# A change to a kernel

A Trainium2 kernel in raw Bass. Each change is traced through the code before it is run; then its result is given, and at the end why.

## The inputs

From the reference program:

~~~python
kernel_name = 'mk_audio_tower_d1_tok_audfeat512_r4_da5b27'
~~~

The reference program's inputs, by name, type and shape:

~~~text
x: float32 [32, 750, 128]
L0_tok_W: float32 [2048, 128]
L0_tok_b: float32 [128]
L0_tok_gamma: float32 [128]
L0_tok_beta: float32 [128]
L0_attn_gamma: float32 [128]
L0_attn_w_qkv: float32 [128, 1536]
L0_attn_b_qkv: float32 [1536]
L0_attn_w_a: float32 [128, 512]
L0_attn_b_a: float32 [512]
L0_attn_w_out: float32 [512, 128]
L0_attn_b_out: float32 [128]
L0_ffn_router_w: float32 [16, 128]
L0_ffn_router_b: float32 [16]
L0_ffn_w1: float32 [16, 512, 128]
L0_ffn_b1: float32 [16, 512]
L0_ffn_w2: float32 [16, 128, 512]
L0_ffn_b2: float32 [16, 128]
~~~

## The kernel

This version passes the check below. Parts that the changes do not touch are left out, as marked.

~~~python
from contextlib import ExitStack
import concourse.bass as bass
from concourse import mybir
F32 = mybir.dt.float32
F32R = mybir.dt.float32r
U32 = mybir.dt.uint32
I32 = mybir.dt.int32
ALU = mybir.AluOpType
ACT = mybir.ActivationFunctionType
AX_X = mybir.AxisListType.X
BATCH, SEQ, D = 32, 750, 128
TOKEN_SIZE, STRIDE = 16, 8
WIN = (SEQ - TOKEN_SIZE) // STRIDE + 1
CELLS = WIN + TOKEN_SIZE // STRIDE - 1
HALVES = TOKEN_SIZE // STRIDE
HEADS, DH = 8, 64
INNER = HEADS * DH
CHUNKS = INNER // 128
EXPERTS, FF = 16, 512
FFC = FF // 128
TOKENS = BATCH * WIN
GB = 4
GROUPS = BATCH // GB
GT = GB * WIN
BLOCK = 128
CAP = TOKENS + BLOCK
CAP += -CAP % BLOCK
BLOCKS = (2 * TOKENS + EXPERTS * (BLOCK - 1)) // BLOCK
# ... lines 29 to 31 left out
EPS = 1e-5
LOG_CAP = 87.3
SCALE = DH ** -0.5
# ... lines 35 to 41 stand in the diff
ROWS_COLS = 0
for _name, _n in (("gamma", D), ("beta", D), ("b_out", D), ("b_v", INNER), ("router_b", GB * EXPERTS)):
    ROWS[_name] = (ROWS_COLS, _n)
    ROWS_COLS += _n
COLS = {}
COLS_COLS = 0
for _name, _n in (("tok_b", 1), ("attn_gamma", 1), ("b_q", CHUNKS), ("b_k", CHUNKS), ("b_a", CHUNKS),
                  ("b1", EXPERTS * FFC), ("router_w", EXPERTS)):
# ... lines 50 to 55 left out
def at(n, size=1):
    return bass.ds(n, size) if not isinstance(n, int) else slice(n, n + size)
def build(nc, x, tok_w, proj_w, out_w, w1, w2, b2, consts, rows, cols, block_nos, out):
    ctx = ExitStack()
    phase_1 = ExitStack()
    phase_2 = ExitStack()
    phase_3 = ExitStack()
    def sb(name, shape, dt=F32, stack=ctx):
        return stack.enter_context(nc.sbuf_tensor(name, shape, dt))
    def sem(name):
        return ctx.enter_context(nc.semaphore(name))
    with ctx:
# ... lines 68 to 70 left out
        def const_of(name, p=128):
            a, n = CONST[name]
            return const[0:p, a:a + n]
        def row_of(name):
            a, n = ROWS[name]
            return row[:, a:a + n]
# ... lines 77 to 84 left out
        h_all = sb("h_all", [WIN, BATCH * D])
        pad = sb("pad", [128, ROW])
        running = sb("running", [WIN, GB + 1, EXPERTS])
# ... lines 88 to 117 left out
        log_growth = sb("log_growth", [128, GB, WIN + 1], stack=phase_2)
        log_sum = sb("log_sum", [128, GB, WIN + 1], stack=phase_2)
        a_cum = [sb(f"a_cum{u}", [128, GB, WIN], stack=phase_2) for u in range(2)]
        a_inv = [sb(f"a_inv{u}", [128, GB, WIN], stack=phase_2) for u in range(2)]
        kb = [sb(f"kb{u}", [128, GT], stack=phase_2) for u in range(2)]
        qT = [sb(f"qT{u}", [128, GT], stack=phase_2) for u in range(2)]
        kT = [sb(f"kT{u}", [128, GT], stack=phase_2) for u in range(2)]
        attnT = [sb(f"attnT{u}", [WIN, 2, GT], stack=phase_2) for u in range(2)]
        xv_hi = [sb(f"xv_hi{u}", [128, GT], F32R, phase_2) for u in range(2)]
        xv_lo = [sb(f"xv_lo{u}", [128, GT], F32R, phase_2) for u in range(2)]
        v = [sb(f"v{u}", [WIN, GB, INNER], stack=phase_2) for u in range(2)]
        oT = [sb(f"oT{c}", [128, GT], stack=phase_2) for c in range(CHUNKS)]
        stat3 = sb("stat3", [WIN, GB, 6], stack=phase_2)
# ... lines 131 to 136 stand in the diff
        top_logit = sb("top_logit", [WIN, GB], stack=phase_2)
        shifted = sb("shifted", [WIN, GB, EXPERTS], stack=phase_2)
        expd = sb("expd", [WIN, GB, EXPERTS], stack=phase_2)
        exp_sum = sb("exp_sum", [WIN, GB], stack=phase_2)
        exp_rec = sb("exp_rec", [WIN, GB], stack=phase_2)
        probs = sb("probs", [WIN, GB, EXPERTS], stack=phase_2)
        top8 = sb("top8", [WIN, GB, 8], stack=phase_2)
        top8_at = sb("top8_at", [WIN, GB, 8], U32, phase_2)
        top8_atf = sb("top8_atf", [WIN, GB, 8], stack=phase_2)
        chosen = sb("chosen", [WIN, 2, GB, EXPERTS], stack=phase_2)
        both = sb("both", [WIN, GB, EXPERTS], stack=phase_2)
# ... lines 148 to 153 stand in the diff
        n_int = sb("n_int", [1, EXPERTS], I32, phase_3)
        tail_at = sb("tail_at", [1, EXPERTS], I32, phase_3)
        tail_f = sb("tail_f", [1, EXPERTS], stack=phase_3)
# ... lines 157 to 179 left out
        bank = [ctx.enter_context(nc.psum_tensor(f"bank{i}", [128, 512], F32)) for i in range(8)]
# ... lines 181 to 184 left out
        const_in = sem("const_in")
# ... lines 186 to 195 left out
        placed_done = sem("placed_done")
# ... lines 197 to 209 left out
        t2_done = sem("t2_done")
        a_done = sem("a_done")
        e_done = sem("e_done")
# ... lines 213 to 234 stand in the diff
        w1_done = sem("w1_done")
        hidden_ps = sem("hidden_ps")
        hidden_done = sem("hidden_done")
# ... lines 238 to 247 left out
        clip_done = sem("clip_done")
        scan_done = sem("scan_done")
        cum_done = sem("cum_done")
# ... lines 251 to 256 stand in the diff
        pad_done = sem("pad_done")
        running_done = sem("running_done")
        stat1_done = sem("stat1_done")
# ... lines 260 to 262 left out
        mv2_done = sem("mv2_done")
        base2_done = sem("base2_done")
        root2_done = sem("root2_done")
        length_done = sem("length_done")
        guarded_done = sem("guarded_done")
        inverse_done = sem("inverse_done")
        scale2_done = sem("scale2_done")
        hb_done = sem("hb_done")
# ... lines 271 to 278 stand in the diff
        probs_done = sem("probs_done")
        top8_done = sem("top8_done")
        top8_at_done = sem("top8_at_done")
# ... lines 282 to 291 stand in the diff
        nb_f_done = sem("nb_f_done")
        nb_end_done = sem("nb_end_done")
        past_done = sem("past_done")
# ... lines 295 to 299 left out
        blk_q_done = sem("blk_q_done")
        blk_t_done = sem("blk_t_done")
        yg_done = sem("yg_done")
# ... lines 303 to 309 stand in the diff
        xv_in = (xv_in0, xv_in1)
        xb_in = [sem(f"xb_in{u}") for u in range(SLOTS)]
        y_out = [sem(f"y_out{u}") for u in range(SLOTS)]
        y_in = [sem(f"y_in{k}") for k in range(OUT_STEPS)]
# ... lines 314 to 320 stand in the diff
        b1_all = col[:, COLS["b1"][0]:COLS["b1"][0] + EXPERTS * FFC]
        router_w = col[:, COLS["router_w"][0]:COLS["router_w"][0] + EXPERTS]
        def by_row(a):
            return a.rearrange("p (b d) -> p b d", b=GB)
        def each_row(name):
            return row_of(name).unsqueeze(1).to_broadcast([WIN, GB, D])
# ... lines 327 to 363 left out
        def has_group(role, lag):
            return 0 <= role - lag < GROUPS
        def has_unit(role, c, lag):
            return 0 <= CHUNKS * role + c - lag < CHUNKS * GROUPS
# ... lines 368 to 435 left out
        def _(pe):
# ... lines 437 to 442 left out
            def step(g, u, role):
                def windows(t, r, half):
                    return t[:].rearrange("p (r b n) -> p r b n", r=STRIDE, b=GB)[:, r, :, half:half + WIN]
                def main(r0, r1):
                    for r in range(r0, r1):
                        for half in range(HALVES):
                            w = slice((half * STRIDE + r) * D, (half * STRIDE + r + 1) * D)
                            mm = split_matmul(bank[u][:, 0:GT], tw_hi[:, w], tw_lo[:, w], windows(x_hi[u], r, half),
# ... lines 451 to 459 left out
                if has_group(role, 1):
# ... lines 461 to 463 left out
                    for b in range(GB):
                        mm = pe.transpose(bank[2][0:WIN, b * D:(b + 1) * D], geluT[1 - u][:, b * WIN:(b + 1) * WIN], ident)
                    mm.then_inc(t1_done, 1)
                if has_group(role, 0):
                    main(2, 5)
                if has_group(role, 3):
                    pe.wait_ge(xs_done, g - 2)
                    for b in range(GB):
                        mm = pe.transpose(bank[3][:, b * WIN:(b + 1) * WIN], xs[1 - u][:, b * D:(b + 1) * D], ident_w)
                    mm.then_inc(t2_done, 1)
# ... lines 474 to 479 left out
            def project_a(g, c):
                project(bank[0], 3 * INNER + c * 128, g).then_inc(a_done, 1)
            def project_v(u, b):
# ... lines 483 to 486 left out
                pe.matmul(bank[5][0:WIN, :], xv_hi[u][:, t], pw_lo[:, w], start=False, stop=True).then_inc(v_done, 1)
# ... lines 488 to 496 left out
                project_v(0, 1)
            def unit(g, u, role, c):
                n = g * CHUNKS + c
# ... lines 500 to 517 stand in the diff
                    if has_unit(role, c, 2):
                        pe.wait_ge(attn_done, n * 2 - 2)
                    for hd in range(2):
                        f = slice(hd * DH, (hd + 1) * DH)
                        for b in range(GB):
                            t = slice(b * WIN, (b + 1) * WIN)
# ... lines 524 to 543 stand in the diff
                        pe.wait_ge(oT_done, n - 2)
                    if c == 2:
                        pe.wait_ge(vT_done, (g + 1) * GB)
                    w = u if c >= 2 else 1 - u
                    for hd in range(2):
                        h0 = (2 * ((c + 2) % CHUNKS) + hd) * DH
                        for b in range(GB):
                            t = slice(b * WIN, (b + 1) * WIN)
                            mm = pe.matmul(bank[2][hd * DH:(hd + 1) * DH, t], v[w][:, b, h0:h0 + DH],
# ... lines 553 to 567 stand in the diff
                        for k in range(CHUNKS):
                            mm = pe.matmul(bank[3][0:WIN, b * D:(b + 1) * D], oT[k][:, b * WIN:(b + 1) * WIN],
                                           ow[:, k * D:(k + 1) * D], start=k == 0, stop=k == CHUNKS - 1)
                    mm.then_inc(proj_done, 1)
            tokenizer_and_attention(pe, step, start, unit)
            def turn_block(j, slot):
                pe.transpose(bank[slot % 2][:, 0:BLOCK], xb[slot][:, 0:D], ident).then_inc(xT_ps, 1)
# ... lines 575 to 577 left out
            def block_step(j, slot, role):
# ... lines 579 to 584 left out
                if has_block(role, 0):
                    pe.wait_ge(xT_done, j + 1)
                    pe.wait_ge(w1_done, j + 1)
                    for f in range(FFC):
                        mm = pe.matmul(bank[4 + slot % 2][:, f * BLOCK:(f + 1) * BLOCK], w1_blk[slot % 2][:, f * 128:(f + 1) * 128],
                                       xbT[slot % 2][:], start=True, stop=True)
                    mm.then_inc(hidden_ps, 1)
                if has_block(role, 1):
# ... lines 593 to 597 left out
                    for f in range(FFC):
                        mm = pe.matmul(bank[6 + p][:, 0:D], hT[p][:, f, :], w2_all[:, bass.ds(e * FF + f * D, D)],
                                       start=f == 0, stop=f == FFC - 1)
                    mm.then_inc(y_ps, 1)
            expert_steps(pe, block_step)
        @block.scalar
        def _(act):
            act.preload_act_table_set("gelu_and_others")
            def split_hi(g, u):
                act.activation(x_hi[u][:], x_raw[u][:], ACT.Copy).then_inc(hi_done, 1)
            act.wait_ge(tw_in, 16)
            act.activation(tw_hi[:], tw_raw[:], ACT.Copy).then_inc(tw_hi_done, 1)
# ... lines 610 to 616 left out
            def step(g, u, role):
                if has_group(role, 1):
# ... lines 619 to 621 left out
                    act.activation(geluT[1 - u][:], bank[1 - u][:, 0:GT], ACT.Gelu, bias=col_of("tok_b")).then_inc(gelu_done, 1)
# ... lines 623 to 625 left out
                if has_group(role, 1):
# ... lines 627 to 629 left out
                    for b in range(GB):
                        ins = act.activation(normed[1 - u][:, b * D:(b + 1) * D], bank[2][0:WIN, b * D:(b + 1) * D], ACT.Identity,
                                             bias=shift1[:, b:b + 1], scale=rstd1[:, b:b + 1])
                    ins.then_inc(normed_done, 1)
                if has_group(role, 3):
                    act.wait_ge(t2_done, g - 2)
                    act.activation(xsT_hi[:, at((g - 3) * GT, GT)], bank[3][:, 0:GT], ACT.Copy).then_inc(xsT_hi_done, 1)
            def exp_minus_a(c, k, reused):
# ... lines 638 to 640 left out
                act.activation(growth[c % 2][:], bank[0][:, 0:GT], ACT.Exp, bias=neg_b_a[:, c:c + 1], scale=-1.0).then_inc(e_done, 1)
# ... lines 642 to 647 left out
            def cumulate(c, k, reused):
                act.wait_ge(scan_done, k + 1)
                if reused:
                    act.wait_ge(qT_done, k - 1)
                    act.wait_ge(kT_done, k - 1)
                act.activation(a_cum[c % 2][:], log_sum[:, :, 1:WIN + 1], ACT.Exp, scale=-1.0).then_inc(cum_done, 1)
                act.activation(a_inv[c % 2][:], log_sum[:, :, 1:WIN + 1], ACT.Exp).then_inc(inv_done, 1)
            def start():
                act.preload_act_table_set("natural_log_exp_and_others")
                act.wait_ge(main_done, GROUPS)
# ... lines 658 to 662 left out
                cumulate(0, 0, False)
            def unit(g, u, role, c):
# ... lines 665 to 670 stand in the diff
                        act.wait_ge(proj_done, g)
                    act.activation(oT[(c + 1) % CHUNKS][:], bank[2][:, 0:GT], ACT.Copy).then_inc(oT_done, 1)
                if has_unit(role, c, -2):
                    exp_minus_a((c + 2) % CHUNKS, n + 2, True)
                if has_unit(role, c, -1):
                    cumulate((c + 1) % CHUNKS, n + 1, has_unit(role, c, 1))
                if has_unit(role, c, 0):
                    act.wait_ge(k_done, n + 1)
                    if has_unit(role, c, 2):
# ... lines 680 to 685 stand in the diff
                if c == 3 and has_group(role, 2):
                    act.wait_ge(shifted_done, g - 1)
                    act.activation(expd[:], shifted[:], ACT.Exp).then_inc(exp_done, 1)
# ... lines 689 to 691 left out
            def block_step(j, slot, role):
                if has_block(role, 0):
                    p = slot % 2
                    e = act.value_load(blk_expert[0:1, at(j)], min_val=0, max_val=EXPERTS - 1)
                    act.wait_ge(hidden_ps, j + 1)
                    for f in range(FFC):
                        ins = act.activation(hT[p][:, f, :], bank[4 + p][:, f * BLOCK:(f + 1) * BLOCK], ACT.Gelu,
                                             bias=b1_all[:, bass.ds(e * FFC + f, 1)])
                    ins.then_inc(hidden_done, 1)
            expert_steps(act, block_step)
        @block.vector
        def _(dve):
            dve.memset(pad[:], 0.0).then_inc(pad_done, 1)
            dve.memset(running[:], 0.0).then_inc(running_done, 1)
            dve.wait_ge(pad_done, 1)
            dve.memset(pad[:, D:D + 1].bitcast(U32), NO_ROW).then_inc(pad_done, 1)
            def split_lo(g, u):
                dve.tensor_tensor(x_lo[u][:, X_SPLIT:], x_raw[u][:, X_SPLIT:], x_hi[u][:, X_SPLIT:].bitcast(F32),
                                  ALU.subtract).then_inc(lo_v_done, 1)
            dve.wait_ge(tw_hi_done, 1)
            dve.tensor_tensor(tw_lo[:], tw_raw[:], tw_hi[:].bitcast(F32), ALU.subtract).then_inc(tw_done, 1)
# ... lines 713 to 717 left out
            dve.wait_ge(const_in, 48)
            dve.tensor_scalar(pw_raw[:], pw_raw[:], col_of("attn_gamma"), None, ALU.mult).then_inc(pw_scaled, 1)
            dve.tensor_scalar(neg_b_a[:], b_a, -1.0, None, ALU.mult).then_inc(neg_b_done, 1)
            dve.wait_ge(pw_hi_done, 1)
            dve.tensor_tensor(pw_lo[:], pw_raw[:], pw_hi[:].bitcast(F32), ALU.subtract).then_inc(pw_done, 1)
            def step(g, u, role):
                if has_group(role, 1):
                    dve.wait_ge(t1_done, g)
                    for b in range(GB):
                        ins = dve.bn_stats(stat1[:, b, :], bank[2][0:WIN, b * D:(b + 1) * D])
                    ins.then_inc(stat1_done, 1)
                    dve.wait_ge(const_in, 48)
                    dve.wait_ge(stat1_done, g)
                    for b in range(GB):
                        ins = dve.bn_aggr(mv1[:, b, :], stat1[:, b, :])
# ... lines 733 to 736 left out
                if has_group(role, 2):
                    dve.wait_ge(h_done, g - 1)
                    for b in range(GB):
                        ins = dve.bn_stats(stat2[:, b, :], h_all[:, at((g - 2) * (GB * D) + b * D, D)])
# ... lines 741 to 743 left out
                    for b in range(GB):
                        ins = dve.bn_aggr(mv2[:, u, b, :], stat2[:, b, :])
# ... lines 746 to 748 left out
                    dve.tensor_scalar(base2[:, GB:2 * GB], mv2[:, u, :, 1], float(D), None, ALU.mult).then_inc(base2_done, 1)
# ... lines 750 to 752 left out
                if has_group(role, 3):
                    dve.wait_ge(xsT_hi_done, g - 2)
                    t = at((g - 3) * GT, GT)
                    dve.tensor_tensor(xsT_lo[:, t], bank[3][:, 0:GT], xsT_hi[:, t].bitcast(F32), ALU.subtract).then_inc(xsT_done, 1)
                if has_group(role, 2):
                    dve.wait_ge(root2_done, g - 1)
                    dve.tensor_tensor(norm2[:, 0, :], root2[:, 0:GB], root2[:, GB:2 * GB], ALU.mult).then_inc(length_done, 1)
# ... lines 760 to 764 left out
                    dve.scalar_tensor_tensor(scale2[:], root2[:, 0:GB], float(D) ** 0.5, norm2[:, 2, :], ALU.mult,
                                             ALU.mult).then_inc(scale2_done, 1)
                    dve.wait_ge(scale2_done, g - 1)
                    for b in range(GB):
                        ins = dve.tensor_scalar(xs[u][:, b * D:(b + 1) * D], h_all[:, at((g - 2) * (GB * D) + b * D, D)],
                                                mv2[:, u, b, 0:1], scale2[:, b:b + 1], ALU.subtract, ALU.mult)
                    ins.then_inc(xs_done, 1)
            def clip(c, k):
                dve.wait_ge(e_done, k + 1)
                dve.tensor_scalar(growth[c % 2][:], growth[c % 2][:], 1.0, 1e10, ALU.add, ALU.min).then_inc(clip_done, 1)
            def scan(k, reused):
# ... lines 776 to 778 left out
                dve.tensor_tensor_scan(log_sum[:].rearrange("p b i -> p (b i)"), log_growth[:].rearrange("p b i -> p (b i)"),
                                       const_of("log_cap"), 0.0, ALU.add, ALU.min).then_inc(scan_done, 1)
            def store_v(w, b, count):
                dve.wait_ge(v_done, count)
                dve.tensor_tensor(v[w][:, b, :], bank[5][0:WIN, :], row_of("b_v"), ALU.add).then_inc(vT_done, 1)
            def start():
                dve.wait_ge(main_done, GROUPS)
# ... lines 786 to 788 left out
                scan(0, False)
                store_v(0, 0, 1)
# ... lines 791 to 796 stand in the diff
                    dve.wait_ge(q_done, n + 1)
# ... lines 798 to 803 stand in the diff
                    dve.wait_ge(sim_done, n * 2 - 1 + hd)
                    if hd == 0 and has_unit(role, c, 3):
                        dve.wait_ge(av_done, n - 2)
                    dve.tensor_tensor(attnT[(c + 1) % 2][:, hd, :], bank[6 + hd][0:WIN, 0:GT], causal,
                                      ALU.mult).then_inc(attn_done, 1)
                if has_unit(role, c, 1):
                    mask(0)
                if has_unit(role, c, 0):
                    dve.wait_ge(kb_done, n + 1)
                    dve.wait_ge(inv_done, n + 1)
                    dve.scalar_tensor_tensor(kT[c % 2][:], a_inv[c % 2][:].rearrange("p b i -> p (b i)"), 1e8,
# ... lines 815 to 830 stand in the diff
                dve.wait_ge(proj_done, g)
                dve.wait_ge(hb_done, g)
                h = at((g - 1) * (GB * D), GB * D)
                dve.tensor_tensor(h_all[:, h], bank[3][0:WIN, :], h_all[:, h], ALU.add).then_inc(h2_done, 1)
                dve.wait_ge(const_in, 48)
                dve.wait_ge(h2_done, g)
# ... lines 837 to 921 stand in the diff
            dve.wait_ge(n_int_done, 1)
            dve.tensor_scalar(nb_int[:], n_int[:], BLOCK.bit_length() - 1, None, ALU.arith_shift_right).then_inc(nb_int_done, 1)
# ... lines 924 to 926 left out
            dve.tensor_tensor_scan(nb_end[:], nb_f[:], zero16[:], 0.0, ALU.add, ALU.add).then_inc(nb_end_done, 1)
# ... lines 928 to 932 left out
            dve.tensor_tensor(past_nb[:], past[:], nb_f[:].unsqueeze(1).to_broadcast([1, BLOCKS, EXPERTS]),
                              ALU.mult).then_inc(past_nb_done, 1)
            dve.tensor_reduce(blk_e[:], past[:], AX_X, ALU.add).then_inc(blk_e_done, 1)
            dve.wait_ge(past_nb_done, 1)
            dve.tensor_reduce(blk_s[:], past_nb[:], AX_X, ALU.add).then_inc(blk_s_done, 1)
            dve.wait_ge(blk_e_done, 1)
            dve.tensor_scalar(blk_expert[:], blk_e[:], float(EXPERTS - 1), None, ALU.min).then_inc(blk_expert_done, 1)
            dve.wait_ge(blk_s_done, 1)
            dve.tensor_tensor(blk_r[:], block_no[:, :, 0], blk_s[:], ALU.subtract).then_inc(blk_r_done, 1)
            dve.tensor_scalar(blk_q[:], blk_e[:], float(CAP), None, ALU.mult).then_inc(blk_q_done, 1)
            dve.wait_ge(blk_q_done, 1)
            dve.scalar_tensor_tensor(blk_t[:], blk_r[:], float(BLOCK), blk_q[:], ALU.mult, ALU.add).then_inc(blk_t_done, 1)
            dve.wait_ge(blk_t_done, 1)
            dve.tensor_scalar(blk_row[:], blk_t[:], float(DUMMY), None, ALU.min).then_inc(table_done, 1)
            dve.wait_ge(table_done, 1)
            dve.wait_ge(experts_in, 48)
            def prepare(j, p):
# ... lines 950 to 952 left out
                dve.tensor_copy(xbT[p][:], bank[p][:, 0:BLOCK]).then_inc(xT_done, 1)
            prepare(0, 0)
            def block_step(j, slot, role):
# ... lines 956 to 959 left out
                if has_block(role, 1):
# ... lines 961 to 963 left out
                    dve.tensor_tensor(yb[p][:], bank[6 + p][:, 0:D], b2_all[:, bass.ds(e * D, D)], ALU.add).then_inc(yb_done, 1)
# ... lines 965 to 967 left out
            for k in range(OUT_STEPS):
# ... lines 969 to 971 left out
                dve.tensor_tensor(f1, f1, f2, ALU.add).then_inc(sum_done2, 1)
                dve.wait_ge(sum_done2, k + 1)
                dve.tensor_tensor(f1, f1, h, ALU.add).then_inc(out_ready, 1)
        @block.gpsimd
        def _(pool):
            def split_lo(g, u):
                pool.tensor_tensor(x_lo[u][:, 0:X_SPLIT], x_raw[u][:, 0:X_SPLIT], x_hi[u][:, 0:X_SPLIT].bitcast(F32),
                                   ALU.subtract).then_inc(lo_p_done, 1)
# ... lines 980 to 983 left out
            pool.wait_ge(const_in, 48)
            pool.wait_ge(pad_done, 2)
            half = BLOCK // 2
            for u in range(2):
                pool.dma_start(sorted_rows[DUMMY + u * half:DUMMY + (u + 1) * half, :], pad[u * half:(u + 1) * half, :]).then_inc(scattered[u], 16)
            def step(g, u, role):
                if has_group(role, 1):
# ... lines 991 to 993 left out
                    pool.tensor_tensor(rstd1[:], var1[:], power[:, 0:GB], ALU.pow).then_inc(rstd1_done, 1)
                    pool.wait_ge(rstd1_done, g)
                    pool.tensor_tensor(shift1[:], neg_mean1[:], rstd1[:], ALU.mult).then_inc(shift1_done, 1)
                if has_group(role, 2):
                    pool.wait_ge(base2_done, g - 1)
                    pool.tensor_tensor(root2[:], base2[:], power, ALU.pow).then_inc(root2_done, 1)
# ... lines 1000 to 1002 left out
                if has_group(role, 1):
                    pool.wait_ge(normed_done, g)
                    pool.tensor_tensor(by_row(scaled[:]), by_row(normed[1 - u][:]), each_row("gamma"), ALU.mult).then_inc(scaled_done, 1)
                    pool.wait_ge(scaled_done, g)
                    pool.tensor_tensor(by_row(h_all[:, at((g - 1) * (GB * D), GB * D)]), by_row(scaled[:]), each_row("beta"), ALU.add).then_inc(h_done, 1)
            def scatter(g, u, batches):
                for b in batches:
                    for t in range(2):
                        pool.indirect_dma_start(sorted_rows, bass.IndirectOffsetOnAxis(ap=place_u[1 - u][:, t * GB + b:t * GB + b + 1], axis=0),
# ... lines 1012 to 1033 stand in the diff
                    last = (slot - 1) % SLOTS
                    pool.wait_ge(yg_done, j)
                    pool.sem_inc(pool_go, 1)
                    pool.indirect_dma_start(results, bass.IndirectOffsetOnAxis(ap=xb[last][:, D:D + 1].bitcast(U32), axis=0),
                                            yg[last][:], None, bounds_check=NO_ROW - 1, oob_is_err=False).then_inc(y_out[last], 16)
            expert_steps(pool, block_step)
def shape_constants(np):
    f = np.float32
    i = np.arange(WIN)
    parts = {
        "ident": np.eye(128),
        "causal": np.tile(np.where(i[None, :] >= i[:, None], SCALE, 0.0), (1, GB)),
        "before": (i[:, None] < i[None, :]).astype(f),
        "ones": np.ones((WIN, WIN)),
        "log_cap": np.tile(np.where(np.arange(WIN + 1) == 0, 0.0, LOG_CAP), (128, GB)),
        "first_row": np.tile(np.arange(EXPERTS) * CAP, (128, GB)),
# ... lines 1050 to 1055 stand in the diff
    for name, a in parts.items():
        out[:a.shape[0], CONST[name][0]:CONST[name][0] + a.shape[1]] = a
    return out
def kernel(x, L0_tok_W, L0_tok_b, L0_tok_gamma, L0_tok_beta, L0_attn_gamma, L0_attn_w_qkv, L0_attn_b_qkv, L0_attn_w_a,
           L0_attn_b_a, L0_attn_w_out, L0_attn_b_out, L0_ffn_router_w, L0_ffn_router_b, L0_ffn_w1, L0_ffn_b1, L0_ffn_w2, L0_ffn_b2):
    import numpy as np
    import concourse.bacc as bacc
    from concourse.bass_utils import run_bass_kernel_spmd
    def repeated(a, n):
        return np.broadcast_to(np.asarray(a).reshape(1, -1), (n, np.asarray(a).size))
    def columns(a):
        return np.asarray(a).reshape(-1, 128).T
    used = np.asarray(x)[:, :CELLS * STRIDE].reshape(GROUPS, GB, CELLS, STRIDE, D)
# ... lines 1069 to 1097 left out
~~~

## The check

Each version is built for the chip and then run in the instruction-level simulator with its race detector on. The run must end, and the outputs must be finite and agree with the reference within bounds. A version can fail by a data race, a semaphore race, a deadlock, NaN or inf, wrong values, a read of memory that it has not written, or a refusal by the build. The simulator fills memory that was never written with NaN and refuses most reads of bytes that still belong to an earlier tile.

## Change 1, to the kernel above

~~~diff
--- before.py
+++ after.py
@@ -35,7 +35,8 @@
 CONST = {}
 CONST_COLS = 0
 for _name, _n in (("ident", 128), ("causal", GT), ("before", WIN), ("ones", WIN), ("log_cap", GB * (WIN + 1)),
-                  ("first_row", GB * EXPERTS), ("expert", GB * EXPERTS), ("result_row", 2 * GB), ("power", 8)):
+                  ("first_row", GB * EXPERTS), ("expert", GB * EXPERTS), ("result_row", 2 * GB),
+                  ("group_tokens", 2 * GB), ("power", 8)):
     CONST[_name] = (CONST_COLS, _n)
     CONST_COLS += _n
 ROWS = {}
@@ -131,6 +132,9 @@
         mv3 = sb("mv3", [WIN, GB, 2], stack=phase_2)
         var3 = sb("var3", [WIN, GB], stack=phase_2)
         rstd3 = sb("rstd3", [WIN, GB], stack=phase_2)
+        neg_mean3 = sb("neg_mean3", [WIN, GB], stack=phase_2)
+        shift3 = sb("shift3", [WIN, GB], stack=phase_2)
+        counts = sb("counts", [WIN, 2, GB, EXPERTS], stack=phase_2)
         xm = [sb(f"xm{u}", [WIN, 2, GB, ROW], stack=phase_2) for u in range(2)]
         xmT = sb("xmT", [128, GT], stack=phase_2)
         logits = sb("logits", [WIN, GB, EXPERTS], stack=phase_2)
@@ -148,6 +152,9 @@
         rank = sb("rank", [WIN, GB, EXPERTS], stack=phase_2)
         ranked = sb("ranked", [WIN, GB, EXPERTS], stack=phase_2)
         place = sb("place", [WIN, 2, GB, EXPERTS], stack=phase_2)
+        place_8 = sb("place_8", [WIN, 2 * GB, 8], stack=phase_2)
+        place_4 = sb("place_4", [WIN, 2 * GB, 4], stack=phase_2)
+        place_2 = sb("place_2", [WIN, 2 * GB, 2], stack=phase_2)
         place_f = sb("place_f", [WIN, 2 * GB], stack=phase_2)
         place_u = [sb(f"place_u{u}", [WIN, 2 * GB], U32, phase_2) for u in range(2)]
         phase_2.close()
@@ -213,22 +220,22 @@
         xv_in0 = sem("xv_in0")
         vT_done = sem("vT_done")
         qT_done = sem("qT_done")
+        xmT_done = sem("xmT_done")
+        router_ps = sem("router_ps")
+        logits_done = sem("logits_done")
         q_done = sem("q_done")
         kb_done = sem("kb_done")
         k_done = sem("k_done")
-        xm_done = sem("xm_done")
-        xmT_ps = sem("xmT_ps")
         kT_done = sem("kT_done")
         attn_done = sem("attn_done")
         sim_done = sem("sim_done")
         both_done = sem("both_done")
+        oT_done = sem("oT_done")
+        prefix_ps = sem("prefix_ps")
+        av_done = sem("av_done")
+        xm_done = sem("xm_done")
         h2_done = sem("h2_done")
-        prefix_ps = sem("prefix_ps")
-        oT_done = sem("oT_done")
-        av_done = sem("av_done")
-        xmT_done = sem("xmT_done")
-        router_ps = sem("router_ps")
-        logits_done = sem("logits_done")
+        xmT_ps = sem("xmT_ps")
         proj_done = sem("proj_done")
         xT_ps = sem("xT_ps")
         xT_done = sem("xT_done")
@@ -251,6 +258,8 @@
         inv_done = sem("inv_done")
         neg_b_done = sem("neg_b_done")
         log_start_done = sem("log_start_done")
+        counts_done = sem("counts_done")
+        shift3_done = sem("shift3_done")
         xm_twice = sem("xm_twice")
         shifted_done = sem("shifted_done")
         exp_done = sem("exp_done")
@@ -271,8 +280,6 @@
         stat3_done = sem("stat3_done")
         mv3_done = sem("mv3_done")
         var3_done = sem("var3_done")
-        rstd3_done = sem("rstd3_done")
-        dest_done = sem("dest_done")
         top_logit_done = sem("top_logit_done")
         sum_done = sem("sum_done")
         rec_done = sem("rec_done")
@@ -282,10 +289,6 @@
         gates_done = sem("gates_done")
         top8_atf_done = sem("top8_atf_done")
         chosen_done = sem("chosen_done")
-        rank_done = sem("rank_done")
-        ranked_done = sem("ranked_done")
-        place_done = sem("place_done")
-        place_f_done = sem("place_f_done")
         tail_f_done = sem("tail_f_done")
         n_int_done = sem("n_int_done")
         nb_int_done = sem("nb_int_done")
@@ -303,7 +306,16 @@
         sum_done2 = sem("sum_done2")
         rstd1_done = sem("rstd1_done")
         scaled_done = sem("scaled_done")
+        rank_done = sem("rank_done")
+        ranked_done = sem("ranked_done")
+        place_done = sem("place_done")
+        place_8_done = sem("place_8_done")
+        place_4_done = sem("place_4_done")
+        place_2_done = sem("place_2_done")
+        place_f_done = sem("place_f_done")
         pool_go = sem("pool_go")
+        rstd3_done = sem("rstd3_done")
+        dest_done = sem("dest_done")
         xv_in1 = sem("xv_in1")
         x_in = (x_in0, x_in1)
         scattered = (scattered0, scattered1)
@@ -314,7 +326,8 @@
         ident_w = const[0:WIN, CONST["ident"][0]:CONST["ident"][0] + WIN]
         causal = const_of("causal", WIN)
         power = const_of("power", WIN)
-        result_row = const_of("result_row", WIN)
+        result_row = const_of("result_row", WIN).rearrange("p (t b) -> p t b", t=2)
+        group_tokens = const_of("group_tokens", WIN).rearrange("p (t b) -> p t b", t=2)
         expert_no = const_of("expert", WIN).rearrange("p (b e) -> p b e", b=GB)
         first_row = const_of("first_row", WIN).rearrange("p (b e) -> p b e", b=GB)
         b_a = col[:, COLS["b_a"][0]:COLS["b_a"][0] + CHUNKS]
@@ -500,18 +513,22 @@
                 if has_unit(role, c, -2):
                     pe.wait_ge(e_done, n + 2)
                     project_a(g if c + 2 < CHUNKS else g + 1, (c + 2) % CHUNKS)
+                if c == 3 and has_group(role, 2):
+                    pe.wait_ge(qT_done, n if has_unit(role, c, 1) else GROUPS * CHUNKS)
+                    pe.wait_ge(xmT_done, g - 1)
+                    for b in range(GB):
+                        mm = pe.matmul(bank[1][0:WIN, GT + b * EXPERTS:GT + (b + 1) * EXPERTS], xmT[:, b * WIN:(b + 1) * WIN],
+                                       router_w, start=True, stop=True)
+                    mm.then_inc(router_ps, 1)
                 if has_unit(role, c, 0):
                     if has_unit(role, c, 1):
                         pe.wait_ge(qT_done, n)
+                    if c == 0 and has_group(role, 3):
+                        pe.wait_ge(logits_done, g - 2)
                     project(bank[1], c * 128, g).then_inc(q_done, 1)
                     if has_unit(role, c, 1):
                         pe.wait_ge(kb_done, n)
                     project(bank[4], INNER + c * 128, g).then_inc(k_done, 1)
-                if c == 1 and has_group(role, 2):
-                    pe.wait_ge(xm_done, g - 1)
-                    for b in range(GB):
-                        mm = pe.transpose(bank[3][:, b * WIN:(b + 1) * WIN], xm[u][:, 0, b, 0:D], ident_w)
-                    mm.then_inc(xmT_ps, 1)
                 if has_unit(role, c, 1):
                     pe.wait_ge(qT_done, n)
                     pe.wait_ge(kT_done, n)
@@ -524,20 +541,19 @@
                             mm = pe.matmul(bank[6 + hd][0:WIN, t], kT[(c + 1) % 2][f, t], qT[(c + 1) % 2][f, t],
                                            start=True, stop=True)
                         mm.then_inc(sim_done, 1)
-                if c == 0 and has_group(role, 3):
-                    pe.wait_ge(both_done, g - 2)
-                    if has_group(role, 2):
-                        pe.wait_ge(h2_done, g - 1)
-                    m = both[:].rearrange("p b e -> p (b e)")
-                    pe.matmul(bank[3][0:WIN, 0:GB * EXPERTS], const_of("before", WIN), m, start=True, stop=True)
-                    pe.matmul(bank[3][0:WIN, 256:256 + GB * EXPERTS], const_of("ones", WIN), m, start=True,
-                              stop=True).then_inc(prefix_ps, 1)
                 if has_unit(role, c, -2) and (c + 2) // CHUNKS + role < GROUPS:
                     pe.wait_ge(vT_done, n + 2)
                     w = u if c < 2 else 1 - u
                     if c == 2:
                         pe.wait_ge(xv_in[w], g * 16 + (48 if u else 32))
                     project_v(w, (c + 2) % CHUNKS)
+                if c == 1 and has_group(role, 3):
+                    pe.wait_ge(both_done, g - 2)
+                    pe.wait_ge(oT_done, n - 2 if has_unit(role, c, 3) else GROUPS * CHUNKS)
+                    m = both[:].rearrange("p b e -> p (b e)")
+                    pe.matmul(bank[2][0:WIN, GT:GT + GB * EXPERTS], const_of("before", WIN), m, start=True, stop=True)
+                    pe.matmul(bank[2][0:WIN, GT + GB * EXPERTS:GT + 2 * GB * EXPERTS], const_of("ones", WIN), m, start=True,
+                              stop=True).then_inc(prefix_ps, 1)
                 if has_unit(role, c, 2):
                     pe.wait_ge(attn_done, n * 2 - 2)
                     if has_unit(role, c, 3):
@@ -553,15 +569,15 @@
                                            attnT[c % 2][:, hd, t], start=True, stop=True)
                     mm.then_inc(av_done, 1)
                 if c == 1 and has_group(role, 2):
-                    pe.wait_ge(xmT_done, g - 1)
+                    pe.wait_ge(xm_done, g - 1)
+                    pe.wait_ge(h2_done, g - 1)
                     for b in range(GB):
-                        mm = pe.matmul(bank[3][0:WIN, b * EXPERTS:(b + 1) * EXPERTS], xmT[:, b * WIN:(b + 1) * WIN],
-                                       router_w, start=True, stop=True)
-                    mm.then_inc(router_ps, 1)
+                        mm = pe.transpose(bank[3][:, b * WIN:(b + 1) * WIN], xm[u][:, 0, b, 0:D], ident_w)
+                    mm.then_inc(xmT_ps, 1)
                 if c == 2 and has_group(role, 1):
                     pe.wait_ge(oT_done, g * CHUNKS)
                     if has_group(role, 2):
-                        pe.wait_ge(logits_done, g - 1)
+                        pe.wait_ge(xmT_done, g - 1)
                     if role == 1:
                         pe.wait_ge(ow_in, 16)
                     for b in range(GB):
@@ -665,6 +681,12 @@
                 n = g * CHUNKS + c
                 if has_unit(role, c, -1):
                     log((c + 1) % CHUNKS, n + 1, True)
+                if c == 2 and has_group(role, 3):
+                    act.wait_ge(prefix_ps, g - 2)
+                    if has_unit(role, c, 3):
+                        act.wait_ge(av_done, n - 2)
+                    act.activation(counts[:].rearrange("p t b e -> p (t b e)"), bank[2][0:WIN, GT:GT + 2 * GB * EXPERTS],
+                                   ACT.Copy).then_inc(counts_done, 1)
                 if has_unit(role, c, 3):
                     act.wait_ge(av_done, n - 2)
                     if c == 3 and has_group(role, 1):
@@ -680,6 +702,14 @@
                         act.wait_ge(kT_done, n - 1)
                     act.activation(kb[c % 2][:], bank[4][:, 0:GT], ACT.Identity, bias=col_of("b_k", c)).then_inc(kb_done, 1)
                 if c == 1 and has_group(role, 2):
+                    act.wait_ge(shift3_done, g - 1)
+                    if has_group(role, 3):
+                        act.wait_ge(scattered[u], (g - u - 2) * (GB * 16) + 16)
+                    for b in range(GB):
+                        ins = act.activation(xm[u][:, 0, b, 0:D], h_all[:, at((g - 2) * (GB * D) + b * D, D)], ACT.Identity,
+                                             bias=shift3[:, b:b + 1], scale=rstd3[:, b:b + 1])
+                    ins.then_inc(xm_done, 1)
+                if c == 2 and has_group(role, 2):
                     act.wait_ge(xmT_ps, g - 1)
                     act.activation(xmT[:], bank[3][:, 0:GT], ACT.Copy).then_inc(xmT_done, 1)
                     act.activation(xm[u][:, 1, :, 0:D], xm[u][:, 0, :, 0:D], ACT.Copy).then_inc(xm_twice, 1)
@@ -791,6 +821,10 @@
                 store_v(0, 1, 2)
             def unit(g, u, role, c):
                 n = g * CHUNKS + c
+                if c == 0 and has_group(role, 3):
+                    choose(g, u)
+                if c == 0 and has_group(role, 2):
+                    statistics_3(g)
                 if has_unit(role, c, -1):
                     scan(n + 1, True)
                 if has_unit(role, c, 0):
@@ -798,6 +832,8 @@
                     dve.wait_ge(cum_done, n + 1)
                     dve.scalar_tensor_tensor(qT[c % 2][:], bank[1][:, 0:GT], col_of("b_q", c),
                                              a_cum[c % 2][:].rearrange("p b i -> p (b i)"), ALU.add, ALU.mult).then_inc(qT_done, 1)
+                if c == 3 and has_group(role, 2):
+                    router_logits(g, role)
                 if has_unit(role, c, -2):
                     clip((c + 2) % CHUNKS, n + 2)
                 def mask(hd):
@@ -815,16 +851,8 @@
                                              kb[c % 2][:], ALU.min, ALU.mult).then_inc(kT_done, 1)
                 if has_unit(role, c, 1):
                     mask(1)
-                if c == 0 and has_group(role, 3):
-                    sort_group(g, u)
                 if has_unit(role, c, -2) and (c + 2) // CHUNKS + role < GROUPS:
                     store_v(u if c < 2 else 1 - u, (c + 2) % CHUNKS, n + 3)
-                if c == 0 and has_group(role, 2):
-                    norm_3(g, u, role)
-                if c == 2 and has_group(role, 2):
-                    router_logits(g)
-                if c == 3 and has_group(role, 2):
-                    choose(g, u)
                 if c == 3 and has_group(role, 1):
                     residual(g)
             def residual(g):
@@ -837,85 +865,55 @@
                 for b in range(GB):
                     ins = dve.bn_stats(stat3[:, b, :], h_all[:, at((g - 1) * (GB * D) + b * D, D)])
                 ins.then_inc(stat3_done, 1)
+            def statistics_3(g):
                 dve.wait_ge(const_in, 48)
-                dve.wait_ge(stat3_done, g)
+                dve.wait_ge(stat3_done, g - 1)
                 for b in range(GB):
                     ins = dve.bn_aggr(mv3[:, b, :], stat3[:, b, :])
                 ins.then_inc(mv3_done, 1)
-                dve.wait_ge(mv3_done, g)
+                dve.wait_ge(mv3_done, g - 1)
+                dve.tensor_scalar(neg_mean3[:], mv3[:, :, 0], -1.0, None, ALU.mult)
                 dve.tensor_scalar(var3[:], mv3[:, :, 1], EPS, None, ALU.add).then_inc(var3_done, 1)
-            def norm_3(g, u, role):
-                dve.wait_ge(rstd3_done, g - 1)
-                if has_group(role, 3):
-                    dve.wait_ge(scattered[u], (g - u - 2) * (GB * 16) + 16)
-                for b in range(GB):
-                    ins = dve.tensor_scalar(xm[u][:, 0, b, 0:D], h_all[:, at((g - 2) * (GB * D) + b * D, D)],
-                                            mv3[:, b, 0:1], rstd3[:, b:b + 1], ALU.subtract, ALU.mult)
-                ins.then_inc(xm_done, 1)
-                dve.tensor_scalar(xm[u][:, :, :, D].bitcast(U32), result_row, 1.0, None, ALU.mult).then_inc(dest_done, 1)
-                dve.wait_ge(dest_done, g * 2 - 3)
-                dve.tensor_scalar(result_row, result_row, float(GT), None, ALU.add).then_inc(dest_done, 1)
-                dve.wait_ge(dest_done, g * 2 - 2)
-            def router_logits(g):
+            def router_logits(g, role):
                 dve.wait_ge(router_ps, g - 1)
-                dve.tensor_tensor(logits[:].rearrange("p b e -> p (b e)"), bank[3][0:WIN, 0:GB * EXPERTS], row_of("router_b"),
+                if has_group(role, 0):
+                    dve.wait_ge(q_done, (g + 1) * CHUNKS)
+                dve.tensor_tensor(logits[:].rearrange("p b e -> p (b e)"), bank[1][0:WIN, GT:GT + GB * EXPERTS], row_of("router_b"),
                                   ALU.add).then_inc(logits_done, 1)
                 dve.wait_ge(logits_done, g - 1)
                 dve.tensor_reduce(top_logit[:], logits[:], AX_X, ALU.max).then_inc(top_logit_done, 1)
                 dve.wait_ge(top_logit_done, g - 1)
                 dve.tensor_tensor(shifted[:], logits[:], spread(top_logit[:]), ALU.subtract).then_inc(shifted_done, 1)
             def choose(g, u):
-                dve.wait_ge(exp_done, g - 1)
+                dve.wait_ge(exp_done, g - 2)
                 dve.tensor_reduce(exp_sum[:], expd[:], AX_X, ALU.add).then_inc(sum_done, 1)
-                dve.wait_ge(sum_done, g - 1)
+                dve.wait_ge(sum_done, g - 2)
                 dve.reciprocal(exp_rec[:], exp_sum[:]).then_inc(rec_done, 1)
-                dve.wait_ge(rec_done, g - 1)
+                dve.wait_ge(rec_done, g - 2)
                 dve.tensor_tensor(probs[:], expd[:], spread(exp_rec[:]), ALU.mult).then_inc(probs_done, 1)
                 dve.wait_ge(const_in, 48)
-                dve.wait_ge(probs_done, g - 1)
+                dve.wait_ge(probs_done, g - 2)
                 for b in range(GB):
                     ins = dve.max(top8[:, b, :], probs[:, b, :])
                 ins.then_inc(top8_done, 1)
                 dve.wait_ge(const_in, 48)
-                dve.wait_ge(top8_done, g - 1)
+                dve.wait_ge(top8_done, g - 2)
                 for b in range(GB):
                     ins = dve.max_index(top8_at[:, b, :], top8[:, b, :], probs[:, b, :])
                 ins.then_inc(top8_at_done, 1)
-                dve.tensor_copy(xm[u][:, :, :, D + 1], top8[:, :, 0:2].rearrange("p b t -> p t b")).then_inc(gates_done, 1)
-                dve.wait_ge(top8_at_done, g - 1)
+                dve.tensor_copy(xm[1 - u][:, :, :, D + 1], top8[:, :, 0:2].rearrange("p b t -> p t b")).then_inc(gates_done, 1)
+                dve.wait_ge(top8_at_done, g - 2)
                 dve.tensor_copy(top8_atf[:], top8_at[:]).then_inc(top8_atf_done, 1)
-                dve.wait_ge(top8_atf_done, g - 1)
+                dve.wait_ge(top8_atf_done, g - 2)
                 for t in range(2):
                     ins = dve.tensor_tensor(chosen[:, t], expert_no, spread(top8_atf[:, :, t]), ALU.is_equal)
                 ins.then_inc(chosen_done, 1)
-                dve.wait_ge(chosen_done, g - 1)
-                dve.tensor_tensor(both[:], chosen[:, 0], chosen[:, 1], ALU.add).then_inc(both_done, 1)
-            def sort_group(g, u):
-                dve.wait_ge(prefix_ps, g - 2)
-                dve.wait_ge(running_done, (g - 3) * (GB + 1) + 1)
-                dve.tensor_copy(running[:, 0, :], running[:, GB, :]).then_inc(running_done, 1)
-                for b in range(GB):
-                    dve.wait_ge(running_done, (g - 3) * (GB + 1) + 2 + b)
-                    dve.tensor_tensor(running[:, b + 1, :], bank[3][0:WIN, 256 + b * EXPERTS:256 + (b + 1) * EXPERTS],
-                                      running[:, b, :], ALU.add).then_inc(running_done, 1)
-                dve.tensor_tensor(rank[:], bank[3][0:WIN, 0:GB * EXPERTS].rearrange("p (b e) -> p b e", b=GB),
-                                  running[:, 0:GB, :], ALU.add).then_inc(rank_done, 1)
-                dve.wait_ge(rank_done, g - 2)
-                dve.tensor_tensor(ranked[:], rank[:], first_row, ALU.add).then_inc(ranked_done, 1)
-                dve.wait_ge(ranked_done, g - 2)
-                for t in range(2):
-                    ins = dve.tensor_tensor(place[:, t], chosen[:, t], ranked[:], ALU.mult)
-                ins.then_inc(place_done, 1)
-                dve.wait_ge(place_done, g - 2)
-                dve.tensor_reduce(place_f[:], place[:].rearrange("p t b e -> p (t b) e"), AX_X, ALU.add).then_inc(place_f_done, 1)
-                dve.wait_ge(place_f_done, g - 2)
-                dve.tensor_copy(place_u[1 - u][:], place_f[:]).then_inc(placed_done, 1)
             tokenizer_and_attention(dve, step, start, unit)
             dve.wait_ge(running_done, GROUPS * (GB + 1) + 1)
             dve.wait_ge(placed_done, GROUPS)
-            counts = running[0:1, GB, :]
-            dve.tensor_tensor(tail_f[:], counts, first_row[0:1, 0, :], ALU.add).then_inc(tail_f_done, 1)
-            dve.tensor_scalar(n_int[:], counts, float(BLOCK - 1), None, ALU.add).then_inc(n_int_done, 1)
+            in_all = running[0:1, GB, :]
+            dve.tensor_tensor(tail_f[:], in_all, first_row[0:1, 0, :], ALU.add).then_inc(tail_f_done, 1)
+            dve.tensor_scalar(n_int[:], in_all, float(BLOCK - 1), None, ALU.add).then_inc(n_int_done, 1)
             dve.memset(zero16[:], 0.0)
             dve.wait_ge(tail_f_done, 1)
             dve.tensor_copy(tail_at[:], tail_f[:]).then_inc(tail_done, 1)
@@ -1012,22 +1010,61 @@
                                                 xm[1 - u][:, t, b, :], None).then_inc(scattered[1 - u], 16)
             def start():
                 pass
+            def sort_group(g, u, role):
+                pool.wait_ge(counts_done, g - 2)
+                pool.wait_ge(running_done, (g - 3) * (GB + 1) + 1)
+                pool.tensor_copy(running[:, 0, :], running[:, GB, :]).then_inc(running_done, 1)
+                for b in range(GB):
+                    pool.wait_ge(running_done, (g - 3) * (GB + 1) + 2 + b)
+                    pool.tensor_tensor(running[:, b + 1, :], counts[:, 1, b, :], running[:, b, :], ALU.add).then_inc(running_done, 1)
+                pool.tensor_tensor(rank[:], counts[:, 0], running[:, 0:GB, :], ALU.add).then_inc(rank_done, 1)
+                pool.wait_ge(rank_done, g - 2)
+                pool.tensor_tensor(ranked[:], rank[:], first_row, ALU.add).then_inc(ranked_done, 1)
+                pool.wait_ge(ranked_done, g - 2)
+                for t in range(2):
+                    ins = pool.tensor_tensor(place[:, t], chosen[:, t], ranked[:], ALU.mult)
+                ins.then_inc(place_done, 1)
+                pool.wait_ge(place_done, g - 2)
+                p = place[:].rearrange("p t b e -> p (t b) e")
+                pool.tensor_tensor(place_8[:], p[:, :, 0:8], p[:, :, 8:16], ALU.add).then_inc(place_8_done, 1)
+                pool.wait_ge(place_8_done, g - 2)
+                pool.tensor_tensor(place_4[:], place_8[:, :, 0:4], place_8[:, :, 4:8], ALU.add).then_inc(place_4_done, 1)
+                pool.wait_ge(place_4_done, g - 2)
+                pool.tensor_tensor(place_2[:], place_4[:, :, 0:2], place_4[:, :, 2:4], ALU.add).then_inc(place_2_done, 1)
+                pool.wait_ge(place_2_done, g - 2)
+                pool.tensor_tensor(place_f[:], place_2[:, :, 0], place_2[:, :, 1], ALU.add).then_inc(place_f_done, 1)
+                pool.wait_ge(place_f_done, g - 2)
+                pool.sem_inc(pool_go, 1)
+                pool.tensor_copy(place_u[1 - u][:], place_f[:]).then_inc(placed_done, 1)
             def unit(g, u, role, c):
+                if c == 0 and has_group(role, 3):
+                    pool.wait_ge(chosen_done, g - 2)
+                    pool.tensor_tensor(both[:], chosen[:, 0], chosen[:, 1], ALU.add).then_inc(both_done, 1)
+                if c == 0 and has_group(role, 2):
+                    pool.wait_ge(var3_done, g - 1)
+                    pool.tensor_tensor(rstd3[:], var3[:], power[:, 0:GB], ALU.pow).then_inc(rstd3_done, 1)
+                    pool.wait_ge(rstd3_done, g - 1)
+                    pool.tensor_tensor(shift3[:], neg_mean3[:], rstd3[:], ALU.mult).then_inc(shift3_done, 1)
                 if c == 0 and has_group(role, 0):
                     h = by_row(h_all[:, at(g * (GB * D), GB * D)])
-                    pool.wait_ge(mv2_done, GROUPS) if role == 0 else None
                     pool.tensor_tensor(h, h, each_row("b_out"), ALU.add).then_inc(hb_done, 1)
-                if c == 3 and has_group(role, 1):
-                    pool.wait_ge(var3_done, g)
-                    pool.tensor_tensor(rstd3[:], var3[:], power[:, 0:GB], ALU.pow).then_inc(rstd3_done, 1)
-                if c in (1, 2) and has_group(role, 3):
-                    if c == 1:
-                        pool.wait_ge(placed_done, g - 2)
-                        pool.wait_ge(gates_done, g - 2)
-                        pool.wait_ge(dest_done, g * 2 - 4)
-                        pool.wait_ge(xm_twice, g - 2)
+                if c == 1 and has_group(role, 2):
+                    if has_group(role, 3):
+                        pool.wait_ge(scattered[u], (g - u - 2) * (GB * 16) + 16)
                         pool.sem_inc(pool_go, 1)
-                    scatter(g, u, range(2 * c - 2, 2 * c))
+                    pool.tensor_copy(xm[u][:, :, :, D].bitcast(U32), result_row).then_inc(dest_done, 1)
+                    pool.wait_ge(dest_done, g * 2 - 3)
+                    pool.tensor_tensor(result_row, result_row, group_tokens, ALU.add).then_inc(dest_done, 1)
+                    pool.wait_ge(dest_done, g * 2 - 2)
+                if c == 2 and has_group(role, 3):
+                    sort_group(g, u, role)
+                    pool.wait_ge(placed_done, g - 2)
+                    pool.wait_ge(gates_done, g - 2)
+                    pool.wait_ge(dest_done, g * 2 - 4)
+                    pool.wait_ge(xm_twice, g - 2)
+                    pool.sem_inc(pool_go, 1)
+                if c >= 2 and has_group(role, 3):
+                    scatter(g, u, range(2 * c - 4, 2 * c - 2))
             tokenizer_and_attention(pool, step, start, unit)
             def block_step(j, slot, role):
                 if has_block(role, 1):
@@ -1050,6 +1087,7 @@
         "expert": np.tile(np.arange(EXPERTS), (128, GB)),
         "result_row": (np.arange(2)[None, :, None] * TOKENS + np.arange(GB)[None, None, :] * WIN
                        + np.arange(128)[:, None, None]).reshape(128, 2 * GB),
+        "group_tokens": np.full((128, 2 * GB), GT),
         "power": np.tile(np.repeat([-0.5, 0.5], GB), (128, 1)),
     }
     out = np.zeros((128, CONST_COLS), f)
~~~

### Trace

1. The hunks, in order.
 - CONST gains `group_tokens`, 8 columns.
 - phase_2 gains `neg_mean3`, `shift3`, `counts`, `place_8`, `place_4` and `place_2`.
 - Semaphores are reordered. New ones are `counts_done`, `shift3_done`, `place_8_done`, `place_4_done` and `place_2_done`.
 - `result_row` and `group_tokens` become [WIN,2,GB] views.
 - PE: router output goes to bank 1 from column GT, at c=3. Prefix output goes to bank 2 from GT, at c=1. The xm transposes stay in bank 3, later in c=1. The projection now waits for `xmT_done`.
 - ACT: new `counts` copy at c=2, `xm` normalisation at c=1, `xmT` and second copy at c=2.
 - DVE: `choose` and `statistics_3` move to c=0, `router_logits` to c=3. `norm_3` and `sort_group` leave.
 - Pool: takes `both`, shift3, the destination column and `sort_group`. Scatter moves to c=2 and c=3. The `mv2_done` wait goes.
 - `shape_constants` fills `group_tokens`.

2. Sizes. WIN = 734//8+1 = 92 and GT = 368. Router columns are 368..431, prefix columns 368..495, within 512. `group_tokens` is full (128,8), matching its 8 columns. The new phase_2 tiles add 992 bytes per partition (512+256+128+64+32). The total cannot be formed from the printed lines, and the growth is small.

3. Does the router in bank 1 meet DVE or an open group? At c=3, n=4g+3, PE waits `qT_done, n`, so the previous q is read. PE writes router, then q. DVE waits `q_done, (g+1)*CHUNKS` = n+1 before reading logits. The next q at c=0 waits `logits_done, g - 2`, which is the preceding unit's count. In the tail roles 8 and 9, `xmT_done` is reached through `shift3_done`, `var3_done` and DVE's `choose`, which follows the old logits. The router matmuls are single start/stop ones ahead of the projection, so the Trainium skill's PSUM rule on clearing has_written over a whole bank breaks no partial sum.

4. Does prefix in bank 2 collide with ACT? At role 3, c=1, n=13: PE waits `oT_done, 11`, then writes prefix, then av. ACT at c=2, n=14, waits `prefix_ps` and `av_done, 12`, which is the av of n=13. It reads counts, then writes oT and reaches `oT_done` 12. PE's next av at n=14 waits exactly `oT_done` 12. In role 9 the wait is for 32, the total. No collision.

5. Bank 3: the transposes wait `h2_done, g - 1`, so the residual read is over; the projection waits `xmT_done, g - 1`. Do these make a cycle? PE c=1 waits xm_done ← ACT c=1 ← shift3 ← Pool c=0 ← DVE c=0. ACT's earlier work in c=1 needs q/k/a products already issued by PE. At c=2, ACT's xmT needs k_done of that unit, issued before the projection. No cycle appears.

6. xm reuse. ACT waits `scattered[u], (g-u-2)*64+16`. For g=4, u=0 that is 144: the initial 16 plus eight DMAs of group 0. The full count is needed and used. The D column is guarded on Pool by the same wait. The gate column in `xm[1-u]` is written after exp_done, which descends from the ACT wait one unit earlier. `place_u[1-u]` is rewritten after Pool's own scattered wait in the previous unit. These close.

7. Pool arithmetic. `running_done` for g=3 is 1, then 2..5 inside the loop and 6 at the end; g=4 waits 6. Each of rank, ranked, place, place_8, place_4, place_2 and place_f has a wait before its reader. All operands are SBUF; bank 2's prefix output reaches Pool only through ACT's `counts`. `dest_done` runs 1,2 at g=2 and 3,4 at g=3, matching 2g-3 and 2g-2. `neg_mean3` has no increment, but `var3_done` is on the next DVE instruction and the skill calls that queue strict FIFO.

8. Is the removed `mv2_done` wait needed? In the last tokenizer step, role 9, Pool waits `base2_done, g - 1` = 8. DVE issues that after xs of groups 0..6, so hb of early groups is ordered. Group 7's hb comes after Pool waited for `chosen_done` from role 3 on, which DVE reaches after its tokenizer part. Closed.

9. `counts`, `both` and `mv3`-side reuse. ACT rewrites `counts` after prefix_ps ← both_done, which Pool issues after waiting for the previous `place_f_done`. Pool rewrites `both` after an earlier `counts_done`. `rstd3`, `shift3` and `neg_mean3` are rewritten after the chain xm_done → router → exp_done → choose. Closed.

10. `chosen` is one buffer, [WIN, 2, GB, EXPERTS]. Who reads it last? At unit g, c=2, Pool runs `pool.tensor_tensor(place[:, t], chosen[:, t], ranked[:], ALU.mult)`. At unit g+1, c=0, DVE writes `dve.tensor_tensor(chosen[:, t], ...)`. Formerly both were on DVE. Does a wait order DVE's write after Pool's read?
 - With g=3, Pool reads at role 3, c=2. DVE writes at g=4, c=0, after `exp_done` 2, plus its own probs, top8 and top8_atf semaphores.
 - exp_done 2 ← shifted ← logits ← router_ps 2 ← xmT_done 2 ← xm_done 2 ← shift3_done 2, which Pool gives at role 3, c=0, before its sort.
 - ACT's counts copy at role 3 precedes the exp, but it feeds the sort and waits only for both_done's product, prefix_ps.
 - Residual at role 3, c=3, waits `hb_done, 3`, given by Pool at role 2, c=0.
 - `both_done` 1 orders Pool's read for `both`, not the later place multiply.
 - `place_done` is waited on only by Pool. `placed_done` is waited on by DVE only after the whole loop. `scattered` for group 0 is first waited for at g=4, c=1, past the write.

11. Can an unprinted line close it? DVE's `choose`, `router_logits` and the printed body of `unit` hold no such wait; the unseen lines of `scan` and the loop driver are not shown. On the printed lines the write and read are unordered from the first reuse, at g=4. A Pool delayed by its chain of counts, running and rank would multiply group 1's choices by group 0's ranks.

12. Weighing. The counts, banks and cycle checks close. The one open fault is write-after-read on `chosen` between DVE and Pool, present on every reuse of the buffer. A race detector should meet it at g=4, before any value comparison. The forecast is a data race.

Verdict before the run: it fails with a data race (chance of passing: 12 in 100).

### Result

The version failed with a data race.

~~~text
RaceCondition: Single-core race (core 0)
WRITE(chosen) without proper synchronization with prior op READ(chosen) which is Pool instruction #76, but this WRITE is only synchronized with Pool instructions through #65.
Prior Instruction I-6376 :  PL TensorTensor wait:S[ranked_done]>=R[Pool_tmp_6314] out=[dt.float32@place_set:[[128, 92], [1, 64]]] in=[dt.float32@chosen_set:[[128, 92], [1, 64]], dt.float32@ranked_set:[[64, 92], [1, 64]]] op=AluOpType.mult 
Current Instruction I-5184 : DVE TensorTensor wait:S[top8_atf_done]>=R[DVE_tmp_5000] out=[dt.float32@chosen_set:[[128, 92], [1, 64]]] in=[dt.float32@const_set+1116:[[1204, 92], [1, 64]], dt.float32@top8_atf_set:[[32, 92], [8, 4], [0, 16]]] op=AluOpType.is_equal 
~~~

## Trying a fix

Step 10 found it: Pool #76, waiting on `ranked_done`, is the place multiply reading `chosen`; DVE's `is_equal` write, behind `top8_atf_done`, is ordered only through Pool #65. That write in `choose` needs the preceding unit's `place_done`, count g - 3.

~~~diff
--- before.py
+++ after.py
@@ -906,4 +906,5 @@
                 dve.tensor_copy(top8_atf[:], top8_at[:]).then_inc(top8_atf_done, 1)
                 dve.wait_ge(top8_atf_done, g - 2)
+                dve.wait_ge(place_done, g - 3)
                 for t in range(2):
                     ins = dve.tensor_tensor(chosen[:, t], expert_no, spread(top8_atf[:, :, t]), ALU.is_equal)
~~~

At g = 4 the wait asks for 1, given by the second multiply of g = 3, so both reads precede the write. At g = 3 it asks for 0 and passes at once. Pool reaches that multiply without any later DVE unit, so no cycle forms. The remaining risk is a fault hidden behind this one, likely where phase_3 tiles reuse phase_2 bytes after `placed_done`; the other printed reuses recount as ordered. Chance of passing: 76 in 100.

The patched version passed the check.

The pass confirms that the added wait orders DVE's rewrite of `chosen` after Pool's multiplies, and that no further fault shows; the patched version was not run on a chip. It cures the fault and keeps every moved stage. It gives up the overlap of that rewrite with the preceding sort's multiply. By the printed lines, a second `chosen` buffer chosen by `u` would also order the two, if its 512 bytes per partition fit; that was not run.

## Why change 1 failed

The rule comes from the message: a write must be ordered after the earlier read. Before the change both accesses sat on DVE, with `place_done` waited for there before the next `choose`.

A chip is exposed too. The Trainium skill's architecture overview calls unsynchronised concurrent access between engines a real hazard, and a late Pool would use the next group's choices (not run).

The trace in hindsight. The forecast was right, by the true cause, and step 10 decided it. One phrase there is false. Step 10 says the counts copy "waits only for both_done's product, prefix_ps"; at role 3, c == 2, ACT also executes `act.wait_ge(av_done, n - 2)`, a count of 12. That wait brings no Pool sort either, so the finding stands. Step 11 left the hidden `scan` and loop lines open, and the message settles that nothing in them orders the pair. The patched version leaves `neg_mean3` as it is and passed, which fits what step 7 closed and settles nothing about a chip. Step 8 calls role 9 the last tokenizer step; the `has_group(role, 3)` branches of `step` still hold at role 10, and role 9 is only the last in which Pool's printed branches there hold. Its finding stands. No second fault was named.

To carry over. When a reader or the writer of a reused buffer moves to another engine, look for a wait that puts the next write after that read, on the read's own count or through a chain of waits. The waits for the data and for other buffers in the same chain may all come from before it.
